# A change to a kernel

A Trainium2 kernel in raw Bass. Each change is traced through the code before it is run; then its result is given, and at the end why.

## The inputs

From the reference program:

~~~python
kernel_name = 'mk_seq_postln_d1_jaxref_r4_c38f5d'
~~~

The reference program's inputs, by name, type and shape:

~~~text
L0_attn_q: float32 [8, 1024, 256]
L0_attn_in_proj_weight: float32 [768, 256]
L0_attn_in_proj_bias: float32 [768]
L0_attn_out_w: float32 [256, 256]
L0_attn_out_b: float32 [256]
L0_attn_rel_pe: float32 [129, 16]
L0_ffn_w1: float32 [1024, 256]
L0_ffn_b1: float32 [1024]
L0_ffn_w2: float32 [256, 1024]
L0_ffn_b2: float32 [256]
~~~

## The kernel

This version passes the check below. Parts that the changes do not touch are left out, as marked.

~~~python
from contextlib import ExitStack
import concourse.bass as bass
from concourse import mybir
F32 = mybir.dt.float32
F32R = mybir.dt.float32r
ALU = mybir.AluOpType
ACT = mybir.ActivationFunctionType
AX_X = mybir.AxisListType.X
P = 128
TERM_Q = (0, 0, 1)
TERM_K = (1, 0, 0)
TERMS = len(TERM_Q)
PARTS = 2
def flat(ap, offset, dims):
    return bass.AP(tensor=ap.tensor, offset=ap.offset + offset, ap=[list(d) for d in dims])
def over(ap, count, at):
    dims = [list(d) for d in ap.ap]
    return bass.AP(tensor=ap.tensor, offset=ap.offset, ap=dims[:at] + [[0, count]] + dims[at:])
def post_ln_block(nc, x, w_in, b_in, w_out, b_out, rel, w1, b1, w2, b2, out):
    B, T, E = x.shape
    R, D = rel.shape
    H = E // D
    HID = w1.shape[0]
    REACH = R // 2
    NT = T // P
    HG = 2
    NG = H // HG
    G = B * NG
    KE = E // P
    KH = HID // P
    VC = D + 1
    PAD = 32
    HALF = REACH
    ROWS = TERMS * D
    QROWS = ROWS + 2
    ROW_TILE = P // HG
    SLOTS = 4
    RIGHT = NT - 2
    KCOLS = (RIGHT + NT + 1) * P
    EPS = 1e-5
    assert R == P + 1 and QROWS <= ROW_TILE and KE == 2 and T == 1024
    outer = ExitStack()
    with outer:
        def sem_in(ctx, name):
            return ctx.enter_context(nc.semaphore(name))
        def sb_in(ctx, name, shape, dt):
            return ctx.enter_context(nc.sbuf_tensor(name, shape, dt))
        q_scr = nc.dram_tensor("q_scr", [PARTS, G, HG * D, T], F32).ap()
        k_scr = nc.dram_tensor("k_scr", [PARTS, G, HG * D, KCOLS], F32).ap()
        v_scr = nc.dram_tensor("v_scr", [G, P, NT * HG * VC], F32).ap()
        BAND_ROW = 3 * P
        band_scr = nc.dram_tensor("band_scr", [SLOTS * HG * NT * P + 1, BAND_ROW], F32).ap()
        o_scr = nc.dram_tensor("o_scr", [B, H, 2, PAD, T // 2], F32).ap()
        inverse_scr = nc.dram_tensor("inverse_scr", [B * T // 512, H, 512], F32).ap()
# ... lines 55 to 65 left out
        TOK = 512
        TT = TOK // P
        HM = P // D
        SPREAD = P // H
        EARLY = 2
# ... lines 71 to 86 left out
        def load_queries(eng, i, c):
            for h in range(HG):
                r0 = h * ROW_TILE
                part = [q_scr[p, i * SLOTS + c, h * D:(h + 1) * D] for p in range(PARTS)]
                eng.dma_start(queries[r0:r0 + 2 * D, c % SLOTS].bitcast(F32),
                              over(part[0], 2, 0)).then_inc(s_q[c % SLOTS], 16)
                eng.dma_start(queries[r0 + 2 * D:r0 + 3 * D, c % SLOTS].bitcast(F32),
                              part[1]).then_inc(s_q[c % SLOTS], 16)
        def load_heads(sp, it, raw):
            a, b = it % EARLY, it // EARLY
            weights = o_scr[b, :, a, D, :]
            sp.dma_start(sums[:, a], weights.rearrange("h (c t) -> h c t", c=SPREAD)).then_inc(s_sums[a], 16)
            for m in range(KE):
                sp.dma_start(raw[:, a, m], o_scr[b, m * HM:(m + 1) * HM, a, 0:D, :]).then_inc(s_heads[a], 16)
        def load_residual(sp, it, raw):
            sp.dma_start(raw[:, it % EARLY], x_rows[it * TOK:(it + 1) * TOK, :]
                         .rearrange("(j p) e -> p j e", p=P)).then_inc(s_xin[it % EARLY], 16)
        def spread_inverse(sp, it, wide):
            a = it % EARLY
            sp.wait_ge(s_rec, it + 1)
            sp.dma_start(inverse_scr[it].rearrange("h (c t) -> h c t", c=SPREAD), inverse[:, a]).then_inc(s_invw[a], 16)
            sp.wait_ge(s_invw[a], 16 * (it // EARLY + 1))
            for m in range(KE):
                sp.dma_start(wide[:, a, m], over(inverse_scr[it, m * HM:(m + 1) * HM, :], D, 1)).then_inc(s_inv[a], 16)
        def invert(dve, it):
            a = it % EARLY
            dve.wait_ge(s_sums[a], 16 * (it // EARLY + 1))
            if it >= EARLY:
                dve.wait_ge(s_invw[a], 16 * (it // EARLY))
            nc.vector.reciprocal(inverse[:, a], sums[:, a]).then_inc(s_rec, 1)
        with ExitStack() as ctx:
            def sb(name, shape, dt):
                return sb_in(ctx, name, shape, dt)
            def sem(name):
                return sem_in(ctx, name)
# ... lines 122 to 129 left out
            bank = [ctx.enter_context(nc.psum_tensor(f"bank{i}", [P, 512], F32)) for i in range(8)]
# ... lines 131 to 169 left out
            PRODUCTS = 12
            token = sb("token", [P, 2], F32)
            STORES = 2 * PARTS + PARTS + 1
            s_passed = sem("waits_passed1")
            s_turned = sem("x_turned")
            s_job = sem("product_ready")
# ... lines 176 to 180 left out
            def key_pieces(half):
                if half == 0:
                    return [(0, HALF, RIGHT * P, bk_right), (HALF, 512, RIGHT * P, bk_left), (2 * P, 512, -2 * P, bk_right)]
                return [(0, 512, RIGHT * P + 512, bk_left), (0, 512, 512 - 2 * P, bk_right)]
# ... lines 185 to 199 left out
            FIRST_SIGN, LAST_JOB = 5, len(jobs) - 1
            block = ctx.enter_context(nc.Block())
            @block.sync
            def _(sp):
# ... lines 204 to 224 left out
                with sp.Fori(0, B // 2) as i:
                    for a in range(2):
                        b = i * 2 + a
                        def rows_of(scr, c):
                            return scr[c, bass.ds(b * NG, NG)].rearrange("g r t -> (g r) t").rearrange(
                                "(m p) t -> p m t", p=P)
                        sp.wait_ge(s_lo, b * 8 + 12)
                        sp.sem_inc(s_passed, 1)
                        for c in range(PARTS):
                            sp.dma_start(rows_of(k_scr, c)[:, :, 0:KCOLS - P],
# ... lines 235 to 238 left out
                        sp.wait_ge(s_vev, b * 4 + 8)
                        sp.sem_inc(s_passed, 1)
                        sp.dma_start(v_scr[bass.ds(b * NG, NG)].rearrange("g p c -> p g c"),
                                     v_s[:, a].rearrange("p g n h d -> p g (n h d)")).then_inc(s_store[a], 16)
                        sp.wait_ge(s_lo, b * 8 + 16)
                        sp.sem_inc(s_passed, 1)
                        for c in range(PARTS):
                            sp.dma_start(rows_of(q_scr, c), q_parts[:, a, c].bitcast(F32)).then_inc(s_store[a], 16)
# ... lines 247 to 253 left out
                def evacuate(n):
                    src, dst = jobs[n]
                    act.wait_ge(s_tr, n + 1)
                    nc.scalar.activation(dst, bank[n % 8][:, 0:len(src) * P], ACT.Copy).then_inc(s_eva, 1)
# ... lines 258 to 331 left out
                def evacuate(n):
                    src, dst = jobs[n]
                    dve.wait_ge(s_tr, n + 1)
                    nc.vector.tensor_copy(dst, bank[n % 8][:, 0:len(src) * P]).then_inc(s_evd, 1)
# ... lines 336 to 363 left out
                        def low_part(dst, src, hi, bias):
                            return nc.vector.scalar_tensor_tensor(out=dst, in0=src, scalar=bias, in1=hi.bitcast(F32),
                                                                  op0=ALU.add, op1=ALU.subtract)
# ... lines 367 to 380 left out
                                    bank[j][:, n * E:(n + 1) * E].rearrange("p (g h d) -> p g h d", g=NG, h=HG),
                                    bv_row[:].rearrange("p (g h d) -> p g h d", g=NG, h=HG), ALU.add)
                            last.then_inc(s_vev, 1)
                        for m in range(2):
                            for half in range(2):
                                n = m * 2 + half
                                col = slice(half * 512, (half + 1) * 512)
                                dve.wait_ge(s_hi, b * 8 + (n + 5))
                                low_part(q_parts[:, a, 1, m, col], bank[4 + n][:, :], q_parts[:, a, 0, m, col],
                                         bq_col[:, m:m + 1]).then_inc(s_lo, 1)
                evacuate(FIRST_SIGN)
                dve.wait_ge(s_sgn, 2)
                for j in range(2):
                    nc.vector.tensor_tensor_reduce(out=w2_s[:, j, :], in0=w2_s[:, j, :], in1=sgn2[:, j, :],
                                                   scale=1.0 / HID, scalar=0.0, op0=ALU.mult, op1=ALU.add,
                                                   accum_out=alpha2[:, j:j + 1]).then_inc(s_dve, 1)
                dve.wait_ge(s_dve, 5)
                for j in range(2):
                    nc.vector.tensor_copy(alpha2_wide[:, j, :], over(alpha2[:, j], P, 1)).then_inc(s_src, 1)
                for n in range(FIRST_SIGN + 2, len(jobs), 2):
                    evacuate(n)
                for j in range(KH):
                    nc.vector.tensor_tensor_reduce(out=w1_s[:, j, :], in0=w1_s[:, j, :], in1=sgn1[:, j, :],
                                                   scale=1.0 / E, scalar=0.0, op0=ALU.mult, op1=ALU.add,
                                                   accum_out=alpha1[:, j:j + 1])
            @block.tensor
            def _(pe):
                def turn_weights(n):
                    src, dst = jobs[n]
                    for j, a in enumerate(src):
                        last = nc.tensor.transpose(bank[n % 8][:, j * P:(j + 1) * P], a, ident[:])
                    last.then_inc(s_tr, 1)
                pe.wait_ge(s_set, 2)
                pe.wait_ge(s_two, 16)
                pe.wait_ge(s_repeat, 1)
                nc.tensor.matmul(bank[4][:, 0:2], repeat[:], rel_two[:],
                                 start=True, stop=True).then_inc(s_spread, 1)
                pe.wait_ge(s_win, 16)
                for n in range(4):
                    turn_weights(n)
                pe.wait_ge(s_dve, 1)
                pe.wait_ge(s_wout, 16)
                turn_weights(4)
                pe.wait_ge(s_eva, 3)
                pe.wait_ge(s_evd, 2)
                with pe.Fori(0, B // 2) as i:
                    for a in range(2):
                        b = i * 2 + a
                        job = 0
                        def free_bank():
                            if job < 4:
                                pe.wait_ge(s_vev, b * 4 + (job + 1))
                            elif job < 8:
                                pe.wait_ge(s_lo, b * 8 + (job + 1))
                            elif job < 12:
                                pe.wait_ge(s_xev, b * 4 + (job - 7))
                            else:
                                pe.wait_ge(s_lo, b * 8 + (job - 3))
                            return bank[job % 8]
                        pe.wait_ge(s_x[a], i * 16 + 16)
                        for half in range(2):
                            for kt in range(KE):
                                dst = free_bank()
                                for j in range(4):
                                    last = nc.tensor.transpose(dst[:, j * P:(j + 1) * P],
                                                               x_s[:, a, half * 4 + j, kt * P:(kt + 1) * P], ident[:])
                                last.then_inc(s_turned, 1)
                                job += 1
                        pe.wait_ge(s_xev, b * 4 + 4)
                        for what in (1, 2, 0):
                            if what == 2:
                                for n0 in range(0, NT, 2):
                                    dst = free_bank()
                                    for n in (n0, n0 + 1):
                                        for kt in range(KE):
                                            last = nc.tensor.matmul(dst[:, (n - n0) * E:(n - n0 + 1) * E],
                                                                    xT[:, a, kt, n * P:(n + 1) * P],
                                                                    wT[:, kt, 2 * E:3 * E],
                                                                    start=(kt == 0), stop=(kt == KE - 1))
                                    last.then_inc(s_job, 1)
                                    job += 1
                                continue
                            shift = HALF if what == 0 else 0
                            for m in range(2):
                                for half in range(2):
                                    dst = free_bank()
                                    for kt in range(KE):
                                        c0 = shift + half * 512
                                        last = nc.tensor.matmul(dst[:, :],
                                                                wT[:, kt, what * E + m * P:what * E + (m + 1) * P],
                                                                xT[:, a, kt, c0:c0 + 512],
                                                                start=(kt == 0), stop=(kt == KE - 1))
                                    last.then_inc(s_job, 1)
                                    job += 1
                pe.wait_ge(s_w, 16 * 2)
                pe.wait_ge(s_lo, 8 * B + 8)
                for n in range(FIRST_SIGN, len(jobs)):
                    if n == FIRST_SIGN:
                        pe.wait_ge(s_sgn, 1)
                    if n == FIRST_SIGN + 4:
                        pe.wait_ge(s_sgn, 2)
                    if n == LAST_JOB:
                        pe.wait_ge(s_src, 2)
                    if n >= 12:
                        pe.wait_ge(s_evd if n % 2 else s_eva, (n - 8) // 2 + 1)
                    turn_weights(n)
        with ExitStack() as ctx:
            def sb(name, shape, dt):
                return sb_in(ctx, name, shape, dt)
            def sem(name):
                return sem_in(ctx, name)
            QT = 4
            UNITS = 2 * NT
            CH = NT
            NM = NT // 2
            LOOK_AHEAD = 24
            BAND_STEPS = 3
            BANDS_OUT = 4
            NARROW = P + 2
            BY_ACT = 10
            PROBS = 8
            LOWEST = -3.0e38
            RING = 3
            LOOPS = (G - 4) // SLOTS
            FIRST, LAST = 1, 1 + LOOPS * SLOTS
            VCOLS = NT * HG * VC
            LOADS = 2 * HG
            READS = (2, 1, 1, 3)
            assert NT == 2 * QT and LAST <= G - 3
            keys = sb("keys", [P, SLOTS, KCOLS], F32R)
            values = sb("values", [P, SLOTS, VCOLS + P // 4], F32)
            band_all = sb("band_all", [P, 2 * P + SLOTS * NT * HG * 2 * P], F32)
            no_band = band_all[:, 0:2 * P]
            band = band_all[:, 2 * P:].rearrange("p (a m h e c) -> p a m h e c", a=SLOTS, m=NM, h=HG, e=2)
            band_out = carried[:].rearrange("p (a h e c) -> p a h e c", a=BANDS_OUT, h=HG, e=2)
            early_raw = band[:, 0, 0:NM // 2].rearrange("p m h e c -> p (m h e c)").rearrange(
                "p (a m t) -> p a m t", a=EARLY, m=KE)
            early_wide = band[:, 0, NM // 2:NM].rearrange("p m h e c -> p (m h e c)").rearrange(
                "p (a m t) -> p a m t", a=EARLY, m=KE)
            early_x = band[:, 1, 0:NM // 2].rearrange("p m h e c -> p (m h e c)").rearrange(
                "p (a t e) -> p a t e", a=EARLY, t=TT)
            probs = sb("probs", [P, PROBS, HG, 512], F32)
            partial_max = sb("partial_max", [P, 2, HG, QT, 2], F32)
            row_max = sb("row_max", [P, HG, 2, QT], F32)
            negative = sb("negative", [P, HG, 2, QT], F32)
            negative_parts = sb("negative_parts", [P, HG, PARTS, 2, QT], F32)
            zero = sb("zero", [P, HG, 2, QT], F32)
            minus_max = sb("minus_max", [HG * PARTS * NT, P], F32R)
            weighted_s = sb("weighted_s", [P, 2, 512], F32)
            ones = sb("ones", [2, 512], F32)
            token = sb("token2", [P, 2], F32)
            weigh_ps = [ctx.enter_context(nc.psum_tensor(f"weigh_ps{a}", [P, HG, 512], F32)) for a in range(2)]
            ring_ps = ctx.enter_context(nc.psum_tensor("ring_ps", [P, RING, 512], F32))
            sum_ps = ctx.enter_context(nc.psum_tensor("sum_ps", [P, 512], F32))
            s_set = sem("constants_set")
            s_one = sem("ones_in")
            s_k = [sem(f"keys_in{a}") for a in range(SLOTS)]
            s_v = [sem(f"values_in{a}") for a in range(SLOTS)]
            s_bp = sem("band_product_ready")
            s_be = sem("band_product_read")
            s_bf = sem("band_ends_filled")
            s_bw = [sem(f"band_written{a}") for a in range(BANDS_OUT)]
            s_b = [sem(f"band_in{m}") for m in range(NM)]
            s_look = sem("look_ready")
            s_seen = sem("look_read")
            s_rm = sem("row_max_ready")
            s_neg = sem("minus_max_ready")
            s_passed = sem("waits_passed")
            s_mm = sem("minus_max_split")
            s_turn = sem("minus_max_turned")
            s_tc = sem("minus_max_copied")
            s_min = [sem(f"minus_max_in{a}") for a in range(SLOTS)]
            s_sc = sem("scores_ready")
            s_pr = sem("probs_ready")
            s_av = sem("weighted_block_ready")
            s_ws = sem("weighted_sum_copied")
            s_ho = [sem(f"weighted_sum_stored{a}") for a in range(2)]
            def looks_at(step, u):
                return 0 <= step * UNITS + u + LOOK_AHEAD < G * UNITS
            TURN_AT = 10
            def turns_at(step, u):
                return u == TURN_AT and 0 <= step + 1 < G
            def bands_at(step, m):
                return 0 <= band_index(step, m) < G * NT
            def look_index(step, u):
                return step * UNITS + u + LOOK_AHEAD
            def band_index(step, m):
                return (step + BAND_STEPS) * NT + m - QT
            def turn_index(step, u):
                return step + 1
            def weighed(m):
                return (2 * m + 1, 2 * m) if m > QT else (2 * m, 2 * m + 1)
            def position(step, m, part):
                return step * UNITS + 2 * m + part
            START = BAND_STEPS
            slot_of, before = {}, {}
            look_heads = {}
            weigh_of, weigh_before = {}, {}
            LOOK_SLOTS = (((0, 1), (2, 0)), ((1, 2), (0, 2)))
            weighs = 0
            in_slot, in_weigh = [None] * RING, [None] * 2
            def occupy(what, slot):
                slot_of[what], before[what] = slot, in_slot[slot]
                in_slot[slot] = what
            for step in range(-START, G):
                for m in range(NT):
                    for u in (2 * m, 2 * m + 1):
                        if turns_at(step, u):
                            occupy(("turn", turn_index(step, u)), 1)
                        if looks_at(step, u):
                            n = look_index(step, u)
                            look_heads[n] = (1, 0) if u % 2 == 0 and (m % 2 == 0) != turns_at(step, u) else (0, 1)
                            slots = LOOK_SLOTS[m % 2][u % 2]
                            for h in look_heads[n]:
                                occupy(("look", HG * n + h), slots[h])
                    for what, filled in ((("scores", position(step, m, 0)), step >= 0),
                                         (("band", band_index(step, m)), bands_at(step, m)),
                                         (("scores", position(step, m, 1)), step >= 0)):
                        if filled:
                            weigh_of[what], weigh_before[what] = weighs % 2, in_weigh[weighs % 2]
                            in_weigh[weighs % 2] = what
                        weighs += 1
            def cnt(i, per_step, value):
                return i * (SLOTS * per_step) + value
            def key_tile(n, tile):
                return RIGHT + n if n <= tile + 1 else n - 2
            block = ctx.enter_context(nc.Block())
            def load_keys(eng, i, c):
                for h in range(HG):
                    r0 = h * ROW_TILE
                    part = [k_scr[p, i * SLOTS + c, h * D:(h + 1) * D] for p in range(PARTS)]
                    eng.dma_start(keys[r0:r0 + D, c % SLOTS].bitcast(F32), part[1]).then_inc(s_k[c % SLOTS], 16)
                    eng.dma_start(keys[r0 + D:r0 + 3 * D, c % SLOTS].bitcast(F32),
                                  over(part[0], 2, 0)).then_inc(s_k[c % SLOTS], 16)
            def load_values(eng, i, c):
                eng.dma_start(values[:, c % SLOTS, 0:VCOLS], v_scr[i * SLOTS + c]).then_inc(s_v[c % SLOTS], 16)
            def band_base(c, m):
                return (c % SLOTS * NM + m) * HG * 2 * P * BAND_ROW + P
            @block.sync
            def _(sp):
                def write_bands(i, n):
                    c, m = n // NM, n % NM
                    if n < BY_ACT:
                        sp.wait_ge(s_be, 2 * n + 2)
                    else:
                        sp.wait_ge(s_bf, cnt(i, NM, n + 1 - BY_ACT))
                    sp.dma_start(flat(band_scr, band_base(c, m), [[BAND_ROW, P], [P * BAND_ROW, HG * 2], [1, 2 * P]]),
                                 band_out[:, n % BANDS_OUT].rearrange("p h e c -> p (h e) c")
                                 ).then_inc(s_bw[n % BANDS_OUT], 16)
                def load_minus_max(i, step):
                    c = step + 1
                    sp.wait_ge(s_tc, cnt(i, 1, c + 1))
                    for h in range(HG):
                        r0 = h * ROW_TILE + ROWS
                        rows = queries[r0:r0 + PARTS, c % SLOTS, :].bitcast(F32)
                        sp.dma_start(rows.rearrange("r (a p) -> r a p", a=NT),
                                     minus_max[h * PARTS * NT:(h + 1) * PARTS * NT, :].bitcast(F32)
                                     .rearrange("r (a p) -> r a p", a=1)).then_inc(s_min[c % SLOTS], 16)
                def store_sums(i, c):
                    sp.wait_ge(s_ws, cnt(i, 1, c + 1))
                    rows = o_scr.rearrange("b h g r t -> (b h g r) t")
                    sp.dma_start(rows[bass.ds((i * SLOTS + c) * P, P)], weighted_s[:, c % 2]).then_inc(s_ho[c % 2], 16)
                def unit(i, step, u):
                    m = u // 2
                    if turns_at(step, u):
                        load_minus_max(i, step)
                    if u == 5 and step > 0:
                        store_sums(i, step - 1)
                    if u % 4 == 3:
                        chunk = band_index(step, m) // 2
                        if 0 <= chunk < G * NM:
                            write_bands(i, chunk)
                sp.wait_ge(s_set, 5)
                for h in range(HG):
                    row = keys[h * ROW_TILE + ROWS:h * ROW_TILE + QROWS].bitcast(F32)
                    sp.dma_start(flat(row, 0, [row.ap[0], [P, SLOTS * KCOLS // P], [1, P]]),
                                 flat(ones[:], 0, [ones[:].ap[0], [0, SLOTS * KCOLS // P], [1, P]])
                                 ).then_inc(s_one, 16)
                for step in range(-START, FIRST):
                    for u in range(UNITS):
                        unit(0, step, u)
                with sp.Fori(0, LOOPS) as i:
                    for k in range(SLOTS):
                        for u in range(UNITS):
                            unit(i, FIRST + k, u)
                for step in range(LAST, G):
                    for u in range(UNITS):
                        unit(0, step, u)
                    if step == G - 2:
                        sp.wait_ge(s_sc, 2 * UNITS * (G - 3))
                        for a in range(2):
                            sp.wait_ge(s_ho[a], 16 * (NG // 2 + 1))
                        for it in range(EARLY):
                            load_heads(sp, it, early_raw)
                        for it in range(EARLY):
                            spread_inverse(sp, it, early_wide)
                        sp.wait_ge(s_sc, 2 * UNITS * (G - 2))
                        for it in range(EARLY):
                            load_residual(sp, it, early_x)
                store_sums(0, G - 1)
                for a in range(2):
                    sp.wait_ge(s_ho[a], 16 * (G // 2 + 1))
            @block.gpsimd
            def _(pool):
                def read_bands(i, n):
                    c, m = n // NM, n % NM
                    pool.wait_ge(s_bw[n % BANDS_OUT], cnt(i, 16 * NM // BANDS_OUT, 16 * (n // BANDS_OUT + 1)))
                    pool.sem_inc(s_passed, 1)
                    def read(e, c0, c1, offset):
                        pool.dma_start(band[:, c % SLOTS, m, :, e, c0:c1],
                                     flat(band_scr, band_base(c, m) + e * P * BAND_ROW + offset,
                                          [[BAND_ROW - 1, P], [2 * P * BAND_ROW, HG], [1, c1 - c0]])
                                     ).then_inc(s_b[m], 16)
                    if m == 0:
                        read(0, HALF, 2 * P, HALF)
                        read(1, 0, 2 * P, 0)
                    elif m == NM - 1:
                        read(0, 0, 2 * P, 0)
                        read(1, 0, P, 0)
                        read(1, P, P + HALF, 2 * P)
                    else:
                        pool.dma_start(band[:, c % SLOTS, m].rearrange("p h e c -> p (h e) c"),
                                     flat(band_scr, band_base(c, m), [[BAND_ROW - 1, P], [P * BAND_ROW, HG * 2], [1, 2 * P]])
                                     ).then_inc(s_b[m], 16)
                def minus_maxima(i, step):
                    c = step + 1
                    pool.wait_ge(s_rm, cnt(i, 2, 2 * c + 2))
                    nc.gpsimd.tensor_tensor(negative[:], zero[:], row_max[:], ALU.subtract)
                    nc.gpsimd.tensor_tensor(negative_parts[:, :, 0].bitcast(F32R), zero[:], row_max[:],
                                            ALU.subtract).then_inc(s_neg, 1)
                    pool.wait_ge(s_neg, cnt(i, 1, c + 1))
                    nc.gpsimd.tensor_tensor(negative_parts[:, :, 1], negative[:], negative_parts[:, :, 0],
                                            ALU.subtract).then_inc(s_mm, 1)
                def fill_ends(i, step, quarter):
                    n = (step + BAND_STEPS) * NM + quarter - 2
                    if BY_ACT <= n < G * NM:
                        pool.wait_ge(s_be, cnt(i, NT, 2 * n + 2))
                        pool.sem_inc(s_passed, 1)
                        tiles = 1 if n % NM == NM - 1 else 2
                        out = band_out[:, n % BANDS_OUT, :, 0:tiles]
                        last = None
                        for e in range(tiles):
                            end = out[:, :, e, P]
                            last = nc.gpsimd.tensor_copy(out[:, :, e, NARROW:2 * P],
                                                         flat(end, 0, [end.ap[0], end.ap[1], [0, P - 2]]))
                        last.then_inc(s_bf, 1)
                def read_chunk(i, step, quarter):
                    chunk = (step + BAND_STEPS) * NM + quarter - 3
                    if 0 <= chunk < G * NM:
                        read_bands(i, chunk)
                def step_of(i, step):
                    if 0 <= step and step + 3 < G:
                        if step > 0:
                            pool.wait_ge(s_sc, cnt(i, 2 * UNITS, step * 2 * UNITS))
                        load_queries(pool, i, step + 3)
                    read_chunk(i, step, 0)
                    fill_ends(i, step, 0)
                    if 0 <= step and step + 3 < G:
                        if step > 0:
                            pool.wait_ge(s_av, cnt(i, NT, step * NT))
                        load_keys(pool, i, step + 3)
                        load_values(pool, i, step + 3)
                    fill_ends(i, step, 1)
                    if 0 <= step + 1 < G:
                        minus_maxima(i, step)
                    read_chunk(i, step, 1)
                    if step == -2:
                        load_queries(pool, 0, 2)
                    fill_ends(i, step, 2)
                    read_chunk(i, step, 2)
                    if step == -2:
                        load_keys(pool, 0, 1)
                        load_values(pool, 0, 0)
                    fill_ends(i, step, 3)
                    read_chunk(i, step, 3)
                    if step == -1:
                        load_keys(pool, 0, 2)
                        load_values(pool, 0, 1)
                        load_values(pool, 0, 2)
                for a in range(2):
                    nc.gpsimd.memset(token[:, a:a + 1], 0.0).then_inc(s_ho[a], 16)
                load_keys(pool, 0, 0)
                nc.gpsimd.memset(no_band, 0.0).then_inc(s_set, 1)
                nc.gpsimd.memset(ones[:], 1.0).then_inc(s_set, 1)
                nc.gpsimd.memset(zero[:], 0.0).then_inc(s_set, 1)
                nc.gpsimd.memset(band[:, :, 0, :, 0, 0:HALF], 0.0).then_inc(s_set, 1)
                nc.gpsimd.memset(band[:, :, NM - 1, :, 1, P + HALF:2 * P], 0.0).then_inc(s_set, 1)
                nc.gpsimd.memset(values[:, :, VCOLS:], 0.0).then_inc(s_set, 1)
                pool.wait_ge(s_set, 6)
                for step in range(-START, FIRST):
                    step_of(0, step)
                with pool.Fori(0, LOOPS) as i:
                    for k in range(SLOTS):
                        step_of(i, FIRST + k)
                for step in range(LAST, G):
                    step_of(0, step)
                for it in range(EARLY):
                    pool.wait_ge(s_heads[it], 16 * KE)
                    pool.wait_ge(s_inv[it], 16 * KE)
                    nc.gpsimd.tensor_tensor(heads[:, it], early_raw[:, it], early_wide[:, it], ALU.mult).then_inc(s_hn, 1)
                for it in range(EARLY):
                    pool.wait_ge(s_xin[it], 16)
                    nc.gpsimd.tensor_tensor(x_bo[:, it], early_x[:, it], over(bo_row[:], TT, 1), ALU.add).then_inc(s_xb, 1)
            @block.scalar
            def _(act):
                def copy_sums(i, c):
                    act.wait_ge(s_av, cnt(i, NT, (c + 1) * NT))
                    act.wait_ge(s_ho[c % 2], cnt(i, 8, 16 * (c // 2 + 1)))
                    nc.scalar.activation(weighted_s[:, c % 2], sum_ps[:], ACT.Copy).then_inc(s_ws, 1)
                def copy_band(i, n):
                    chunk, e = n // 2, n % 2
                    act.wait_ge(s_bp, cnt(i, NT, n + 1))
                    if e == 0 and chunk >= BANDS_OUT:
                        act.wait_ge(s_bw[chunk % BANDS_OUT], cnt(i, 16 * NM // BANDS_OUT, 16 * (chunk // BANDS_OUT)))
                    product, kept = weigh_ps[weigh_of["band", n]], band_out[:, chunk % BANDS_OUT, :, e]
                    width = 2 * P if n % NT == NT - 1 else NARROW
                    if chunk < BY_ACT and width == NARROW:
                        end = product[:, :, P]
                        nc.scalar.activation(kept[:, :, NARROW:2 * P], flat(end, 0, [end.ap[0], end.ap[1], [0, P - 2]]),
                                             ACT.Copy)
                    nc.scalar.activation(kept[:, :, 0:width], product[:, :, 0:width], ACT.Copy).then_inc(s_be, 1)
                def copy_turned(i, n):
                    act.wait_ge(s_turn, cnt(i, 1, n + 1))
                    nc.scalar.activation(minus_max[:], ring_ps[0:HG * PARTS * NT, slot_of["turn", n], 0:P],
                                         ACT.Copy).then_inc(s_tc, 1)
                def expo(i, step, m, part):
                    at = position(step, m, part)
                    u = weighed(m)[part]
                    act.wait_ge(s_sc, cnt(i, 2 * UNITS, 2 * (at + 1)))
                    nc.scalar.activation(probs[:, u % PROBS], weigh_ps[weigh_of["scores", at]][:],
                                         ACT.Exp).then_inc(s_pr, 1)
                def pair(i, step, m):
                    if turns_at(step, 2 * m):
                        copy_turned(i, turn_index(step, 2 * m))
                    if step >= 0:
                        expo(i, step, m, 0)
                    if m == 1 and step > 0:
                        copy_sums(i, step - 1)
                    if bands_at(step, m):
                        copy_band(i, band_index(step, m))
                    if step >= 0:
                        expo(i, step, m, 1)
                for step in range(-START, FIRST):
                    for m in range(NT):
                        pair(0, step, m)
                with act.Fori(0, LOOPS) as i:
                    for k in range(SLOTS):
                        for m in range(NT):
                            pair(i, FIRST + k, m)
                for step in range(LAST, G):
                    for m in range(NT):
                        pair(0, step, m)
                copy_sums(0, G - 1)
            @block.vector
            def _(dve):
                def look(i, n):
                    c, li = n // UNITS, n % UNITS
                    tile, half = li // 2, li % 2
                    g, e = tile // QT, tile % QT
                    if half == 0:
                        reads = 16 * READS[tile // 2]
                        if tile % 2 == 0:
                            dve.wait_ge(s_b[tile // 2], cnt(i, reads, (c + 1) * reads))
                            dve.sem_inc(s_passed, 1)
                        dve.wait_ge(s_look, cnt(i, HG * UNITS, HG * (n + 1)))
                        first, second = slot_of["look", HG * n], slot_of["look", HG * n + 1]
                        nc.vector.reduce_max(partial_max[:, g, :, e, 0], ring_ps[:, first:second + 1],
                                             AX_X).then_inc(s_seen, HG)
                        if li % NT == 0 and n > 0:
                            row_maxima(i, n)
                        return
                    for h in range(HG):
                        dve.wait_ge(s_look, cnt(i, HG * UNITS, HG * n + h + 1))
                        dve.sem_inc(s_passed, 1)
                        mine = band[:, c % SLOTS, tile // 2, h, tile % 2]
                        bias = flat(no_band, 0, [mine.ap[0], [mine.offset - no_band.offset, 2], [1, 2 * P]])
                        both = ring_ps[:, slot_of["look", HG * n + h]].rearrange("p (a c) -> p a c", a=2)
                        nc.vector.tensor_tensor_reduce(out=both, in0=both, in1=bias, scale=1.0, scalar=LOWEST,
                                                       op0=ALU.add, op1=ALU.max, accum_out=partial_max[:, g, h, e, 1:2]
                                                       ).then_inc(s_seen, 1)
                def row_maxima(i, n):
                    g = (n // NT - 1) % 2
                    dve.wait_ge(s_seen, cnt(i, HG * UNITS, HG * n))
                    nc.vector.tensor_reduce(row_max[:, :, g], partial_max[:, g], AX_X, ALU.max).then_inc(s_rm, 1)
                def unit(i, step, u):
                    if looks_at(step, u):
                        look(i, look_index(step, u))
                    if look_index(step, u) == G * UNITS:
                        row_maxima(i, G * UNITS)
                dve.wait_ge(s_set, 5)
                for step in range(-START, G):
                    for u in range(UNITS):
                        unit(0, step, u)
                for it in range(EARLY):
                    invert(dve, it)
            @block.tensor
            def _(pe):
                def query_rows(c, h, rows, c0, c1):
                    return queries[h * ROW_TILE:h * ROW_TILE + rows, c % SLOTS, c0:c1]
                def key_rows(c, h, rows, c0, c1):
                    return keys[h * ROW_TILE:h * ROW_TILE + rows, c % SLOTS, c0:c1]
                def wait_for(i, reader):
                    if reader:
                        kind, n = reader
                        if kind == "look":
                            pe.wait_ge(s_seen, cnt(i, HG * UNITS, seen_count(n)))
                        elif kind == "turn":
                            pe.wait_ge(s_tc, cnt(i, 1, n + 1))
                        elif kind == "scores":
                            pe.wait_ge(s_pr, cnt(i, UNITS, n + 1))
                        else:
                            pe.wait_ge(s_be, cnt(i, NT, n + 1))
                def seen_count(n):
                    return n // HG * HG + HG if n // HG % 2 == 0 else n + 1
                def ring_bank(i, what):
                    wait_for(i, before[what])
                    return ring_ps[:, slot_of[what]]
# ... lines 898 to 912 left out
                def look(i, n, h):
                    c, li = n // UNITS, n % UNITS
                    tile, half = li // 2, li % 2
                    if li == 0 and h == look_heads[n][0]:
                        pe.wait_ge(s_k[c % SLOTS], i * (16 * LOADS) + 16 * LOADS * (c // SLOTS + 1))
                    dst = ring_bank(i, ("look", HG * n + h))
                    c0 = (tile + half * QT) * P
                    nc.tensor.matmul(dst, query_rows(c, h, ROWS, tile * P, (tile + 1) * P),
                                     key_rows(c, h, ROWS, c0, c0 + 512), start=True, stop=True,
                                     tile_position=(h * ROW_TILE, 0)).then_inc(s_look, 1)
                def turn_max(i, n):
                    pe.wait_ge(s_mm, cnt(i, 1, n + 1))
                    dst = ring_bank(i, ("turn", n))
                    nc.tensor.transpose(dst[0:HG * PARTS * NT, 0:P],
                                        negative_parts[:].rearrange("p h c g t -> p (h c g t)"),
                                        ident[:]).then_inc(s_turn, 1)
# ... lines 929 to 962 left out
                def weighted(i, c, n):
                    pe.wait_ge(s_pr, cnt(i, UNITS, c * UNITS + 2 * n + 2))
                    if n == 0:
                        pe.wait_ge(s_v[c % SLOTS], i * 16 + 16 * (c // SLOTS + 1))
                        if c > 0:
                            pe.wait_ge(s_ws, cnt(i, 1, c))
                    for h in range(HG):
                        for g in range(2):
# ... lines 971 to 975 left out
                def lagging(i, step, m):
                    if m >= 2 and step >= 0:
                        weighted(i, step, m - 2)
                    elif step > 0:
                        weighted(i, step - 1, NT - 2 + m)
                def products(i, step, m, part):
                    looked = looks_at(step, 2 * m + part)
                    n = look_index(step, 2 * m + part)
                    first = look_heads[n][0] if looked else 0
                    if looked:
                        look(i, n, first)
                    if step >= 0:
                        weigh(step, m, part, 1 - first)
                        weigh(step, m, part, first)
                    if looked:
                        look(i, n, 1 - first)
# ... lines 992 to 1018 left out
        with ExitStack() as ctx:
            def sb(name, shape, dt):
                return sb_in(ctx, name, shape, dt)
            def sem(name):
                return sem_in(ctx, name)
            IT = B * T // TOK
            HALVES = 2
            SKIPS = 4
            assert KH == 2 * TT and T == 2 * TOK and IT >= 4 and TT == 2 * HALVES
            inverse_wide = sb("inverse_wide", [P, 2, KE, TOK], F32)
            heads_raw = sb("heads_raw", [P, 2, KE, TOK], F32)
# ... lines 1030 to 1049 left out
            att_ps = ctx.enter_context(nc.psum_tensor("att_ps", [P, TT, E], F32))
            turn_ps = ctx.enter_context(nc.psum_tensor("turn_ps", [P, KE, TOK], F32))
            hid_ps = [ctx.enter_context(nc.psum_tensor(f"hid_ps{a}", [P, TOK], F32)) for a in range(2)]
            out_ps = ctx.enter_context(nc.psum_tensor("out_ps", [P, TT, E], F32))
# ... lines 1054 to 1081 left out
            def _(sp):
                for it in range(EARLY, IT):
                    sp.wait_ge(s_rec, it - 1)
                    sp.wait_ge(s_xb, it - 1)
                    sp.wait_ge(s_hn, it - 1)
                    load_heads(sp, it, heads_raw)
                    load_residual(sp, it, x_in)
                    spread_inverse(sp, it, inverse_wide)
            @block.gpsimd
            def _(pool):
                def divide(it):
                    a = it % 2
                    pool.wait_ge(s_heads[a], 32 * (it // 2 + 1))
                    pool.wait_ge(s_inv[a], 32 * (it // 2 + 1))
                    if it >= 2:
                        pool.wait_ge(s_att, it - 1)
                    nc.gpsimd.tensor_tensor(heads[:, a], heads_raw[:, a], inverse_wide[:, a],
                                            ALU.mult).then_inc(s_hn, 1)
                def residual(it):
                    a = it % 2
                    pool.wait_ge(s_xin[a], 16 * (it // 2 + 1))
                    if it >= 2:
                        pool.wait_ge(s_y, it - 1)
                    nc.gpsimd.tensor_tensor(x_bo[:, a], x_in[:, a], over(bo_row[:], TT, 1), ALU.add).then_inc(s_xb, 1)
                def skip(it):
                    pool.wait_ge(s_x1, it + 1)
                    if it >= SKIPS:
                        pool.wait_ge(s_z, it - SKIPS + 1)
                    nc.gpsimd.tensor_tensor(x1_b2[:, it % SKIPS], x1[:, it % 2], over(b2_row[:], TT, 1),
                                            ALU.add).then_inc(s_x1b, 1)
                def add_skip(it):
                    pool.wait_ge(s_zp, HALVES * (it + 1))
                    pool.wait_ge(s_x1b, it + 1)
                    nc.gpsimd.tensor_tensor(z[:, it % 2], z[:, it % 2], x1_b2[:, it % SKIPS], ALU.add).then_inc(s_z, 1)
                def y_root(it):
                    pool.wait_ge(s_yv, it + 1)
                    if it >= 1:
                        pool.wait_ge(s_yd, it)
                    nc.gpsimd.tensor_tensor(y_var[:], y_mv[:, :, 1], over(eps_col[:, 0], TT, 1), ALU.add).then_inc(s_ye, 1)
                    pool.wait_ge(s_ye, it + 1)
                    if it >= 1:
                        pool.wait_ge(s_x1, it)
                    nc.gpsimd.tensor_tensor(y_rstd[:], y_var[:], minus_half[:], ALU.pow).then_inc(s_yd, 1)
                def z_root(it):
                    pool.wait_ge(s_zv, it + 1)
                    if it >= 1:
                        pool.wait_ge(s_zd, it)
                    nc.gpsimd.tensor_tensor(z_var[:], z_mv[:, :, 1], over(eps_col[:, 0], TT, 1), ALU.add).then_inc(s_ze, 1)
                    pool.wait_ge(s_ze, it + 1)
                    if it >= 1:
                        pool.wait_ge(s_fin, it)
                    nc.gpsimd.tensor_tensor(z_rstd[:], z_var[:], minus_half[:], ALU.pow).then_inc(s_zd, 1)
# ... lines 1134 to 1154 left out
            def _(dve):
                def scale(it, half):
                    dve.wait_ge(s_ff, HALVES * it + half + 1)
                    if it >= 2 and half == 0:
                        dve.wait_ge(s_fin, it - 1)
                    t = slice(half * HALVES, (half + 1) * HALVES)
                    nc.vector.tensor_tensor(z[:, it % 2, t], out_ps[:, t], over(alpha2_row[:], TT // HALVES, 1),
                                            ALU.mult).then_inc(s_zp, 1)
                def low_part(it, j):
                    count = it * KH + (j + 1)
                    dve.wait_ge(s_g, count)
                    if j == 0 and it >= 2:
                        dve.wait_ge(s_ff, HALVES * (it - 1))
                    nc.vector.tensor_tensor(hidden[:, it % 2, 1, j], gelu[:, j % 2], hidden[:, it % 2, 0, j].bitcast(F32),
                                            ALU.subtract).then_inc(s_lo, 1)
                def split_x1T(it):
                    dve.wait_ge(s_xh, it + 1)
                    nc.vector.tensor_tensor(x1T[:, it % 2, 1], turn_ps[:], x1T[:, it % 2, 0].bitcast(F32),
                                            ALU.subtract).then_inc(s_x1T, 1)
                def add_residual(it):
                    dve.wait_ge(s_att, it + 1)
                    dve.wait_ge(s_xb, it + 1)
                    if it >= 1:
                        dve.wait_ge(s_x1, it)
                    nc.vector.tensor_tensor(y[:], att_ps[:], x_bo[:, it % 2], ALU.add).then_inc(s_y, 1)
                def y_statistics(it):
                    dve.wait_ge(s_y, it + 1)
                    for t in range(TT):
                        last = nc.vector.bn_stats(y_stats[:, t, :], y[:, t])
                    last.then_inc(s_ys, 1)
                    dve.wait_ge(s_ys, it + 1)
                    for t in range(TT):
                        last = nc.vector.bn_aggr(y_mv[:, t, :], y_stats[:, t, :])
                    last.then_inc(s_yv, 1)
                def normalize_y(it):
                    dve.wait_ge(s_yd, it + 1)
                    if it >= 2:
                        dve.wait_ge(s_turn, it - 1)
                        dve.wait_ge(s_x1b, it - 1)
                    for t in range(TT):
                        last = nc.vector.tensor_scalar(x1[:, it % 2, t], y[:, t], y_mv[:, t, 0:1], y_rstd[:, t:t + 1],
                                                       ALU.subtract, ALU.mult)
                    last.then_inc(s_x1, 1)
                def z_statistics(it):
                    dve.wait_ge(s_z, it + 1)
                    for t in range(TT):
                        last = nc.vector.bn_stats(z_stats[:, t, :], z[:, it % 2, t])
                    last.then_inc(s_zs, 1)
                    dve.wait_ge(s_zs, it + 1)
                    for t in range(TT):
                        last = nc.vector.bn_aggr(z_mv[:, t, :], z_stats[:, t, :])
                    last.then_inc(s_zv, 1)
                def z_shift_of(it):
                    dve.wait_ge(s_zd, it + 1)
                    if it >= 1:
                        dve.wait_ge(s_fin, it)
                    nc.vector.scalar_tensor_tensor(out=z_shift[:], in0=z_mv[:, :, 0], scalar=-1.0, in1=z_rstd[:],
                                                   op0=ALU.mult, op1=ALU.mult).then_inc(s_shift, 1)
# ... lines 1213 to 1249 left out
            def _(act):
                def gelus(it, js):
                    for j in js:
                        count = it * KH + (j + 1)
                        act.wait_ge(s_h, count)
                        if count > 2:
                            act.wait_ge(s_lo, count - 2)
                        if j == 0 and it >= 2:
                            act.wait_ge(s_ff, HALVES * (it - 1))
                        nc.scalar.activation(gelu[:, j % 2], hid_ps[j % 2][:], ACT.Gelu, bias=b1_col[:, j:j + 1],
                                             scale=alpha1[:, j:j + 1])
                        nc.scalar.activation(hidden[:, it % 2, 0, j], hid_ps[j % 2][:], ACT.Gelu,
                                             bias=b1_col[:, j:j + 1], scale=alpha1[:, j:j + 1]).then_inc(s_g, 1)
                def copy_turned(it):
                    act.wait_ge(s_turn, it + 1)
                    nc.scalar.activation(x1T[:, it % 2, 0], turn_ps[:], ACT.Copy).then_inc(s_xh, 1)
                def finish(it):
                    a = it % 2
                    act.wait_ge(s_shift, it + 1)
                    if it >= 2:
                        act.wait_ge(s_out[a], 16 * (it // 2))
                    for t in range(TT):
                        last = nc.scalar.activation(fin[:, a, t], z[:, a, t], ACT.Identity, bias=z_shift[:, t:t + 1],
                                                    scale=z_rstd[:, t:t + 1])
                    last.then_inc(s_fin, 1)
                def store(it):
                    a = it % 2
                    act.wait_ge(s_fin, it + 1)
                    act.dma_start(out_rows[it * TOK:(it + 1) * TOK, :].rearrange("(j p) e -> p j e", p=P),
                                  fin[:, a]).then_inc(s_out[a], 16)
# ... lines 1280 to 1294 left out
            def _(pe):
# ... lines 1296 to 1306 left out
                def turn(it):
                    pe.wait_ge(s_x1, it + 1)
                    if it >= 1:
                        pe.wait_ge(s_x1T, it)
                    for kt in range(KE):
                        for t in range(TT):
                            last = nc.tensor.transpose(turn_ps[:, kt, t * P:(t + 1) * P],
                                                       x1[:, it % 2, t, kt * P:(kt + 1) * P], ident[:])
                    last.then_inc(s_turn, 1)
# ... lines 1316 to 1326 left out
                def layer2(it, t, c):
                    if c == 0:
                        if t == 0:
                            pe.wait_ge(s_g, (it + 1) * KH)
                        if t % HALVES == 0 and it >= 1:
                            pe.wait_ge(s_zp, HALVES * (it - 1) + t // HALVES + 1)
                    elif t == 0:
                        pe.wait_ge(s_lo, (it + 1) * KH)
                    for j in range(KH):
                        last = nc.tensor.matmul(out_ps[:, t], hidden[:, it % 2, c, j, t * P:(t + 1) * P], sign2T[:, j],
                                                start=(c == 0 and j == 0), stop=(c == 1 and j == KH - 1))
                    if c == 1 and t % HALVES == HALVES - 1:
                        last.then_inc(s_ff, 1)
                project(0)
                turn(0)
                project(1)
                for it in range(IT + 1):
                    for j in range(KH):
                        if it < IT:
                            layer1(it, j)
                        if it + 2 < IT and j % 2:
                            project(it + 2, tiles=range(j // 2, j // 2 + 1))
                        if 0 <= it - 1:
                            layer2(it - 1, j // 2, j % 2)
                        if j == 4 and it + 1 < IT:
                            turn(it + 1)
_INS = ['L0_attn_q', 'L0_attn_in_proj_weight', 'L0_attn_in_proj_bias', 'L0_attn_out_w', 'L0_attn_out_b',
        'L0_attn_rel_pe', 'L0_ffn_w1', 'L0_ffn_b1', 'L0_ffn_w2', 'L0_ffn_b2']
_OUTS = [((8, 1024, 256), 'float32')]
def kernel(**inputs):
# ... lines 1357 to 1362 left out
    for name in _INS:
        a = _np.ascontiguousarray(inputs[name])
        arrays[f"in_{name}_dram"] = a
        args.append(nc.dram_tensor(f"in_{name}_dram", a.shape, _mybir.dt.from_np(a.dtype), kind="ExternalInput").ap())
    for i, (shape, dtype) in enumerate(_OUTS):
        dt = _mybir.dt.from_np(_np.dtype(dtype))
        args.append(nc.dram_tensor(f"out_{i}_dram", shape, dt, kind="ExternalOutput").ap())
# ... lines 1370 to 1374 left out
~~~

## The check

Each version is built for the chip and then run in the instruction-level simulator with its race detector on. The run must end, and the outputs must be finite and agree with the reference within bounds. A version can fail by a data race, a semaphore race, a deadlock, NaN or inf, wrong values, a read of memory that it has not written, or a refusal by the build. The simulator fills memory that was never written with NaN and refuses most reads of bytes that still belong to an earlier tile.

## Change 1, to the kernel above

~~~diff
--- before.py
+++ after.py
@@ -493,7 +493,7 @@
             UNITS = 2 * NT
             CH = NT
             NM = NT // 2
-            LOOK_AHEAD = 24
+            LOOK_AHEAD = 22
             BAND_STEPS = 3
             BANDS_OUT = 4
             NARROW = P + 2
@@ -557,7 +557,7 @@
             s_ho = [sem(f"weighted_sum_stored{a}") for a in range(2)]
             def looks_at(step, u):
                 return 0 <= step * UNITS + u + LOOK_AHEAD < G * UNITS
-            TURN_AT = 10
+            TURN_AT = 12
             def turns_at(step, u):
                 return u == TURN_AT and 0 <= step + 1 < G
             def bands_at(step, m):
@@ -741,12 +741,12 @@
                         load_keys(pool, i, step + 3)
                         load_values(pool, i, step + 3)
                     fill_ends(i, step, 1)
-                    if 0 <= step + 1 < G:
-                        minus_maxima(i, step)
                     read_chunk(i, step, 1)
                     if step == -2:
                         load_queries(pool, 0, 2)
                     fill_ends(i, step, 2)
+                    if 0 <= step + 1 < G:
+                        minus_maxima(i, step)
                     read_chunk(i, step, 2)
                     if step == -2:
                         load_keys(pool, 0, 1)
~~~

### Trace

1. Hunks.
   - Hunk 1: `LOOK_AHEAD` 24→22. Every look runs two units later, which shifts `ring_ps` slots, `s_look`, `s_seen`, `s_rm` and the place of the `s_b` waits.
   - Hunk 2: `TURN_AT` 10→12, which touches ring slot 1, `s_turn`, `s_tc` and the SP load of `minus_max`.
   - Hunk 3: on Pool, `minus_maxima` moves behind `read_chunk(1)`, the step -2 query load and `fill_ends(2)`.

2. Does the turn still follow its data? Look n sits at position n-22. The second row maximum of c is made at look 16(c+1), which is step c-1, u=10. The turn is at u=12. For the last block, index 1024 falls at step 62, u=10, and turn 63 comes at u=12. This closes.

3. Ring at u=12 (m=6, even): `(m % 2 == 0) != turns_at` is false, so the heads are (0,1). The turn takes slot 1, whose earlier holder is u=10 h0. Look h0 takes slot 0 (u=11 h0), and h1 takes slot 1 after `s_tc`. DVE's `first:second+1` is 0:2. Every predecessor is earlier in PE order, so the ring holds. Steps 1 to 4 repeat with period 16, and `weighs` grows by 24 a step, so the Fori pattern is steady.

4. Can the moved Pool work deadlock? `fill_ends(2)` at step s waits for band index 8(s+3)+1, which ACT copies at m=5. ACT's `copy_turned` comes at m=6, after it. SP's write at u=11 needs that fill and precedes its load at u=12. `read_chunk(1)` needs the SP write at u=3. Look 16(s+2) needs chunk 4(s+2), read at step s-1, quarter 3. No cycle appears.

5. Reuse of `row_max`: the next write to half 0 is at step c, u=2. PE's turn at u=12 of step c-1 waited on `s_mm`, and its later looks feed DVE. This is ordered.

6. The `s_b[m]` counters are shared by all c, and DVE waits at `(c + 1) * reads`. Is that wait passed before Pool issues chunk m of c+1?
   - m=0: the wait is at look li=0, step c-2, u=10. The next read comes after `minus_maxima` of step c-2, whose `s_rm` follows that look. Ordered.
   - m=3: the wait is at step c-1, u=6. The next read is `read_chunk(2)`, still after `minus_maxima`. Ordered.

7. m=2: the wait is at li=8, step c-1, u=2. The next read is `read_chunk(1)` of step c-1, no longer behind `minus_maxima`. For step ≥ 0, `fill_ends(1)` has n = 4(s+3)-1 ≥ 11 and waits for band m=3. That band follows PE's look at u=6, which waited for u=5 to be seen, so order remains.
   At step -1, n is 7, below `BY_ACT`, so no such wait exists. Chunk 6 then depends only on `s_bw`, reached through band m=1. PE's look at u=2 there has only seen look 7 h0. DVE's wait `s_b[2] >= 16` at look 8 may still be pending when chunk 6 is issued onto `s_b[2]`.

8. m=1: the wait is at li=4, now step c-2, u=14 (formerly u=12). The next chunk, 4(c+1)+1, is written by SP at u=15 of step c-2 after band m=7, and read at step c-1, quarter 0. PE's look at u=14 waits for u=12 (slot 1) and u=13 h0 (slot 2), not for its own reading. Formerly this proved u=12 seen; now the wait sits on u=14 itself.
   Does `s_sc` at step c-1 help? In `products`, both weighs at u=15 come before the second look, and that second look is the one waiting on u=14's slot 2. The first look of u=15 waits only on u=13 h1. So scores do not cover it. The pair order is partly unseen; the slot table places the band between the two parts, as ACT does.

9. Can the second DMA meet the first wait? The Trainium skill's DMA page says that with two DMAs in flight on one semaphore, the later one's early engine completions can fill the earlier one's count. Pool never waits for the completion of chunk m of c, so `s_b[1] >= 16(c+1)` can be met by mixed increments. In practice the earlier DMA is about a step old, so values would probably come out right; the ordering is what is missing.

10. Weighing: slots, deadlock and row-maximum reuse hold. The lost order between DVE's waits on `s_b[1]` (and `s_b[2]` at step -1) and the next increments is met first. The matching data hazard on `band` rests on the same wait. The forecast is a semaphore race, with some doubt from the unseen PE `pair` order.

Verdict before the run: it fails with a semaphore race (chance of passing: 22 in 100).

### Result

The version failed with a semaphore race.

~~~text
SemaphoreRace: Pool (I-1140) increments semaphore 165:band_in0 from 32 to 48 and is not ordered after DVE (I-2376)'s wait for it >= 32, which can be met by Pool (I-1116) (incremented it to 16), Pool (I-1117) (incremented it to 32) and also by Pool (I-1117) (incremented it to 32) and this update: on hardware the wait may pass after either.
~~~

## Trying a fix

The message concerns `s_b[0]`. DVE waits for 32 at look 0; Pool adds 16 and 32 with the two reads of chunk 0, then 48 with the first read of chunk 4. With `LOOK_AHEAD = 22` look 0 falls at step -2, u=10, not u=8. Chunk 4 needs band 9, made at m=5 of that step, likely once look 0 is issued but not seen. Pool reads it at step -2, quarter 3, where `minus_maxima` does not run, so step 6 fails there. The first hunk set this off. Steps 7 and 8 name the same slip at `s_b[2]` and `s_b[1]`. A repair must order each chunk's increments after DVE's wait for the chunk `NM` earlier. `read_bands` serves every m, so one `s_seen` wait there covers all, including step -1.

~~~diff
--- before.py
+++ after.py
@@ -685,4 +685,6 @@
                 def read_bands(i, n):
                     c, m = n // NM, n % NM
+                    if n >= NM:
+                        pool.wait_ge(s_seen, cnt(i, HG * UNITS, HG * ((n - NM) * (UNITS // NM) + 1)))
                     pool.wait_ge(s_bw[n % BANDS_OUT], cnt(i, 16 * NM // BANDS_OUT, 16 * (n // BANDS_OUT + 1)))
                     pool.sem_inc(s_passed, 1)
~~~

Look 4(n - 4) holds DVE's `s_b` wait for chunk n - 4, and its `reduce_max` brings `s_seen` to exactly the awaited count. For quarter q that look sits at unit 4q - 2, before the bands of chunk n, and its own chunk was read a step earlier, so no cycle appears. Only DVE increments `s_seen`. `s_bw` stays safe because ACT waits for the earlier write. The left-out PE order and another fault behind this one remain the risk. Chance of passing: 85 in 100.

The patched version passed the check.

The pass confirms the ordering under the detector; it was not run on a chip. The patch cures the fault and keeps all three hunks, but Pool may no longer read a chunk ahead of that look; where `minus_maxima` already orders it, the wait is redundant. The forecast's "before the bands of chunk n" is false: the look precedes only the second band. "must order" is too narrow: waiting for the earlier reads' completion would serve.

## Why change 1 failed

An increment that a wait did not count is safe when ordered after the wait, or after the increments it counted; the two reads of chunk 4 on `s_b[0]` had neither. The settled semaphore rule decides this. With 24, look 1's second head at u = 9 reused slot 0 of look 0, so PE had passed a wait on `s_seen` before band 9. A chip could therefore read a stale band; not run.

The trace in hindsight. The class was reached through sibling counters, while the reported one was cleared. Steps 7 to 9 decided it: a lost `s_seen` order before the next `s_b` increment.

Step 6 is false at c = 0: "The next read comes after `minus_maxima` of step c-2". Step -2 runs none; the first is at step -1.

Step 10 is false: it has the lost order on `s_b[1]` "met first"; the message names `band_in0`.

The message shows neither pair of steps 7 and 8, and no run tested them alone. The patched version guards both, since its wait covers every chunk from `NM` on. The result leaves the doubt about scores in step 8 open. Steps 7 and 8, and the account above of why band 9 was ordered with 24, rest on the left-out `pair` order of PE.

To carry over. When a look-ahead shift moves waits on a counter shared by successive chunks, check every counter in the steady state and in the prologue steps, where guards such as `0 <= step + 1` remove the wait that orders the steady state.
